# A change to a kernel

A Trainium2 kernel in raw Bass. Each change is traced through the code before it is run; then its result is given, and at the end why.

## The inputs

From the reference program:

~~~python
kernel_name = 'mk_flamingo_gated_d2_seqx_r8_19c38b'
~~~

The reference program's inputs, by name, type and shape:

~~~text
x: float32 [8, 128, 512]
ctx_4096: float32 [8, 128, 512]
mask_1x1xSxS2_ff0: float32 [1, 1, 128, 128]
g_xattn: float32 [2]
g_ffn: float32 [2]
L0_xattn_q_proj_w: float32 [4096, 512]
L0_xattn_k_proj_w: float32 [1024, 512]
L0_xattn_v_proj_w: float32 [1024, 512]
L0_xattn_o_proj_w: float32 [512, 4096]
L0_xattn_q_norm_w: float32 [128]
L0_xattn_k_norm_w: float32 [128]
L0_ffn_up: float32 [16, 32, 128]
L0_ffn_down: float32 [16, 128, 32]
L0_ffn_perm: int32 [512]
L1_xattn_Wt: float32 [128, 128]
L1_xattn_Wp: float32 [128, 128]
L1_xattn_Wg: float32 [128, 128]
L1_xattn_Wz: float32 [128, 16]
L1_xattn_gn_w: float32 [128]
L1_xattn_gn_b: float32 [128]
L1_ffn_gate_w: float32 [8, 512]
L1_ffn_gate_b: float32 [8]
L1_ffn_expert_w: float32 [8, 512, 512]
L1_ffn_expert_b: float32 [8, 512]
~~~

## The kernel

This version passes the check below. Parts that the changes do not touch are left out, as marked.

~~~python
from contextlib import ExitStack
import concourse.bass as bass
from concourse.bass import IndirectOffsetOnAxis
from concourse import mybir
F32 = mybir.dt.float32
F32R = mybir.dt.float32r
I32 = mybir.dt.int32
ALU = mybir.AluOpType
ACT = mybir.ActivationFunctionType
LN_EXP_SET = "natural_log_exp_and_others"
AX_X = mybir.AxisListType.X
P = 128
B = 8
HB = B // 2
D = 512
KT = D // P
T = B * P
HG = 4
G = 8
UNITS = G * B
E = 8
FH = 16
FD = D // FH
HALF = 512
EPS = 1e-5
EXTRA = B - 1
TILES = E + EXTRA
ROW = D + 4
RSTD, SHIFT, TOKEN = D, D + 1, D + 2
# ... lines 30 to 36 stand in the diff
THIRDS = ((0, HB), (HB, HB + 2), (HB + 2, B))
def reached(eng, sem, value):
    if not (isinstance(value, int) and value <= 0):
        eng.wait_ge(sem, value)
def per_block(col, n):
    return col.unsqueeze(2).to_broadcast([P, col.shape[1], n])
def blocks(ap, k=HG):
    return ap.rearrange("p (k n) -> p k n", k=k)
def newton_rsqrt(eng, sem, count, half, seed, tmp, out, three_halves):
# ... lines 46 to 49 left out
    eng.tensor_tensor(tmp, three_halves[:, 0:tmp.shape[1]], tmp, ALU.subtract).then_inc(sem, 1)
# ... lines 51 to 77 left out
    def sb(self, name, shape, dt=F32):
        return self.ctx.enter_context(self.nc.sbuf_tensor(name, shape, dt))
    def sem(self, name):
        self.sems.append(self.nc.alloc_semaphore(name))
        return self.sems[-1]
# ... lines 83 to 85 left out
def project_kv(nc, d, s):
    with ExitStack() as ctx:
# ... lines 88 to 105 left out
        rstd = m.sb("k_rstd", [P, 2, HG])
# ... lines 107 to 119 left out
        w_hi_done, w_lo_done = m.sem("kvw_hi_done"), m.sem("kvw_lo_done")
# ... lines 121 to 242 left out
        def _(dve):
            dve.memset(s.eps[:, :], EPS).then_inc(s.eps_set, 1)
            def split_w(w, kts):
                for kt in kts:
                    if w == 0:
                        dve.wait_ge(first_ld[kt], 32)
                    else:
                        dve.wait_ge(w_ld[w % 2], 16 * ((w + 1) // 2))
                    if w >= 2:
                        dve.wait_ge(kv_done, B * (w - 1))
                    dve.tensor_copy(w_hi[:, w % 2, kt, :], w_raw[:, w % 2, kt, :]).then_inc(w_hi_done, 1)
                    dve.wait_ge(w_hi_done, KT * w + kt + 1)
                    dve.tensor_tensor(w_lo[:, w % 2, kt, :], w_raw[:, w % 2, kt, :],
                                      w_hi[:, w % 2, kt, :].bitcast(F32), ALU.subtract).then_inc(w_lo_done, 1)
# ... lines 257 to 347 left out
def attention(nc, d, s, block):
    with ExitStack() as ctx:
# ... lines 350 to 371 left out
        rstd = m.sb("q_rstd", [P, 2, HG])
# ... lines 373 to 404 left out
        def run(eng, stages):
            def step(g, odd, b):
                for stage, ahead in stages:
                    u = 8 * g + b + ahead
                    if not isinstance(u, int) or 0 <= u < UNITS:
                        stage(u, (b + ahead) % B, g + (b + ahead) // B, (odd + (b + ahead) // B) % 2)
            for b in range(2, B):
                step(-1, 1, b)
            for b in range(B):
                step(0, 0, b)
            with eng.Fori(0, (G - 2) // 2) as r:
                for b in range(B):
                    step(2 * r + 1, 1, b)
                for b in range(B):
                    step(2 * r + 2, 0, b)
            for b in range(B):
                step(G - 1, 1, b)
            for b in range(4):
                step(G, 0, b)
        @block.sync
        def _(sp):
            def loads(g):
# ... lines 427 to 441 left out
                v_half(1)
# ... lines 443 to 461 stand in the diff
            sp.wait_ge(o_done, UNITS)
# ... lines 463 to 468 stand in the diff
                act.activation(oT_hi[:, :], oT_ps[:, :], ACT.Copy).then_inc(oT_hi_done, 1)
# ... lines 470 to 476 left out
            def qT_copy(u, b, g, odd):
                act.wait_ge(qT_done, u + 1)
                reached(act, s_done, u - 1)
                act.activation(qT_sb[:, b % 2, :], qT_ps[:, :], ACT.Copy).then_inc(qT_copied, 1)
            def pT_split(u, b, g, odd):
                act.wait_ge(pT_done, u + 1)
                reached(act, pv_done, u)
                act.activation(pT_hi[:, :], pT_ps[:, :], ACT.Copy).then_inc(pT_hi_done, 1)
            def wq_split(kt):
                def stage(u, b, g, odd):
# ... lines 487 to 490 left out
                    act.activation(wq_hi[odd][:, kt, :], wq_raw[:, kt, :], ACT.Copy).then_inc(wq_hi_done, 1)
                return stage
            def wo_split(h):
                def stage(u, b, g, odd):
# ... lines 495 to 498 left out
                    act.activation(wo_hi[odd][:, h, :], wo_raw[:, h, :], ACT.Copy).then_inc(wo_hi_done, 1)
                return stage
            def v_split(u, b, g, odd):
                reached(act, v_ld[b // 4], 16 * g)
                reached(act, pv_done, u - 3)
                act.activation(v_hi[:, b % 4, :], v_raw[:, b, :], ACT.Copy).then_inc(v_hi_done, 1)
            def q_stats(u, b, g, odd):
# ... lines 506 to 515 left out
                act.activation(seed[:, b % 2, :], lnss[:, b % 2, :], ACT.Exp, scale=-0.5).then_inc(seed_done, 1)
            def seed_ln2(u, b, g, odd):
                if after(u, b, g, HB - 1):
                    act.wait_ge(xval_done, 1)
                    act.activation(s.xtmp[:, 0:HB], s.xval[:, 0:HB], ACT.Ln, scale=2.0).then_inc(xln_ln, 1)
                    act.wait_ge(xln_ln, 1)
# ... lines 522 to 528 stand in the diff
                            .then_inc(xT_copied[1], 1)
            def copy_z(*bs):
                for n in bs:
                    act.wait_ge(s.z_done, n + 1)
                    act.activation(s.z[:, n, :], z_ps[n][:, :], ACT.Copy).then_inc(s.z_copied[1], 1)
# ... lines 534 to 546 left out
        def _(pool):
# ... lines 548 to 563 left out
            def wo_split(h):
                def stage(u, b, g, odd):
# ... lines 566 to 568 left out
                    pool.tensor_tensor(wo_lo[odd][:, h, :], wo_raw[:, h, :], wo_hi[odd][:, h, :].bitcast(F32),
                                       ALU.subtract).then_inc(wo_lo_done, 1)
                return stage
            def q_rstd(u, b, g, odd):
# ... lines 573 to 576 left out
                newton_rsqrt(pool, newton, 3 * u, val[:, b % 2, :], seed[:, b % 2, :], tmp[:, b % 2, :],
                             rstd[:, b % 2, :], s.c15).then_inc(rstd_done, 1)
            def normalise_x(n):
                pool.tensor_scalar(xln2[:, n, :], s.x[:, n, :], mv[:, n, 0:1], s.xrstd[:, n:n + 1],
                                   ALU.subtract, ALU.mult).then_inc(xln_done[0], 1)
# ... lines 582 to 591 left out
            run(pool, [(v_split, 2), (normalize, 0), (q_rstd, 2), (rstd_ln2, -3)]
                + [(wq_split(kt), 7 - kt) for kt in range(KT)] + [(wo_split(h), 4 - h) for h in range(HG)])
# ... lines 594 to 606 stand in the diff
                    .then_inc(oT_lo_done, 1)
            def mask_max(u, b, g, odd):
                dve.wait_ge(s_done, u + 1)
                reached(dve, pT_done, u - 1)
                dve.tensor_tensor(blocks(p_sb[:, b % 2, :]), blocks(s_ps[:, :]),
                                  mask[:, :].unsqueeze(1).to_broadcast([P, HG, P]), ALU.add).then_inc(masked, 1)
# ... lines 613 to 620 left out
            def q_scale(u, b, g, odd):
                dve.wait_ge(rstd_done, u + 1)
                reached(dve, qT_done, u - 1)
                dve.tensor_tensor(blocks(q_sb[:, b % 2, :]), blocks(q_ps[b % 2][:, :]),
                                  per_block(rstd[:, b % 2, :], P), ALU.mult).then_inc(q_scaled, 1)
# ... lines 626 to 633 left out
            def accumulate(u, b, g, odd):
                dve.wait_ge(o_done, u + 1)
                reached(dve, acc_done, u)
                dve.scalar_tensor_tensor(out=s.x[:, b, :], in0=o_ps[b % 2][:, :], scalar=s.tgates[:, 0:1],
                                         in1=s.x[:, b, :], op0=ALU.mult, op1=ALU.add).then_inc(acc_done, 1)
            def x_stats(u, b, g, odd):
                if isinstance(g, int) and g == G - 1:
                    dve.wait_ge(acc_done, u + 1)
                    layernorm_stats(dve, s, b, x_step, 2 * b).then_inc(x_step, 1)
                    if b % HB == HB - 1:
# ... lines 644 to 650 stand in the diff
            def normalise_ln2(u, b, g, odd):
                if after(u, b, g, HB - 1):
# ... lines 653 to 655 left out
                    for n in (2, 3):
                        dve.tensor_scalar(xln2[:, n, :], s.x[:, n, :], mv[:, n, 0:1], s.xrstd[:, n:n + 1],
                                          ALU.subtract, ALU.mult).then_inc(xln_done[1], 1)
# ... lines 659 to 749 left out
def middle(nc, d, s, block):
    with ExitStack() as ctx:
# ... lines 752 to 784 left out
        res_done, ctx_scaled, centred = m.sem("res_done"), m.sem("ctx_scaled"), m.sem("centred")
        s.res_done, s.centred, s.row_done, s.p_done, s.att_done = res_done, centred, row_done, p_done, att_done
# ... lines 787 to 790 left out
        y_ps, p_ps, sm_ps = [s.ps[i] for i in (0, 2, 3)], [s.ps[i] for i in (4, 5, 0, 2)], s.ps[1]
# ... lines 792 to 807 left out
        def _(sp):
# ... lines 809 to 818 left out
            for c, (lo, hi) in enumerate(THIRDS):
# ... lines 820 to 822 left out
            for e in (6, 7):
                sp.dma_start(s.exp_w[:, e, :, :], d.exp_w[e]).then_inc(s.exp_ld[e // 2], 16)
# ... lines 825 to 832 stand in the diff
                act.wait_ge(z_done, b + 1)
                act.activation(s.z[:, b, :], z_ps[b][:, :], ACT.Copy).then_inc(z_copied[1], 1)
            copy_z(4)
            act.wait_ge(xval_done, 2)
            act.activation(xtmp[:, H1], xval[:, H1], ACT.Ln, scale=2.0).then_inc(xln_ln, 1)
            act.wait_ge(xln_ln, 2)
            act.activation(xseed[:, H1], xtmp[:, H1], ACT.Exp, scale=-0.5).then_inc(xseed_done, 1)
            def normalise2(b):
                act.activation(xln2[:, b, :], s.x[:, b, :], ACT.Identity, bias=xshift[:, b:b + 1],
                               scale=xrstd[:, b:b + 1]).then_inc(xln_done[2], 1)
# ... lines 843 to 846 left out
            def copy_g(b):
                act.wait_ge(g_done, b + 1)
                act.activation(s.g[:, b, :], g_ps[b % 2][:, :], ACT.Copy).then_inc(g_copied, 1)
            def seed3(c):
                cols = slice(*THIRDS[c])
                act.wait_ge(xval3_done, c + 1)
                act.activation(xtmp[:, cols], xval[:, cols], ACT.Ln, scale=2.0).then_inc(xln3_ln, 1)
                act.wait_ge(xln3_ln, c + 1)
                act.activation(xseed[:, cols], xtmp[:, cols], ACT.Exp, scale=-0.5).then_inc(xseed3_done, 1)
            def normalise3(c):
                act.wait_ge(xshift3_done, c + 1)
                for b in range(*THIRDS[c]):
                    reached(act, p_done, b - HB + 1)
                    act.activation(xln[:, b % HB, :], s.x[:, b, :], ACT.Identity, bias=xshift[:, b:b + 1],
                                   scale=xrstd[:, b:b + 1]).then_inc(xln3_done, 1)
# ... lines 862 to 895 left out
        def _(pool):
# ... lines 897 to 906 left out
            def rstd3(c):
                cols = slice(*THIRDS[c])
# ... lines 909 to 944 left out
        def _(dve):
# ... lines 946 to 979 left out
            def update_x(b):
# ... lines 981 to 983 left out
                return dve.scalar_tensor_tensor(out=s.x[:, b, :], in0=y_ps[b % 3][:, :], scalar=s.tgates[:, 2:3],
                                                in1=s.x[:, b, :], op0=ALU.mult, op1=ALU.add)
            def shift(c):
                dve.wait_ge(xrstd3_done, c + 1)
                negated_shift(dve, s, slice(*THIRDS[c]), xrstd, xshift).then_inc(xshift3_done, 1)
# ... lines 989 to 995 stand in the diff
            dve.wait_ge(zmv_done, B)
            dve.wait_ge(dev_step, 1)
            dve.tensor_tensor(dev[:, :], s.zmv[:, :, 0], s.gmean[:, :], ALU.subtract).then_inc(dev_step, 1)
# ... lines 999 to 1002 left out
            dve.tensor_tensor(dev[:, :], dev[:, :], s.zmv[:, :, 1], ALU.add).then_inc(dev_step, 1)
# ... lines 1004 to 1006 left out
            for b in range(B):
# ... lines 1008 to 1012 left out
                dve.tensor_tensor_reduce(out=prod[:, b % 2, :], in0=p_ps[b % 4][:, :], in1=s.g[:, b, :],
                                         scale=1.0, scalar=0.0, op0=ALU.mult, op1=ALU.add,
                                         accum_out=row[:, b:b + 1]).then_inc(row_done, 1)
            dve.wait_ge(gvar_done, 1)
            dve.tensor_copy(s.gvar[:, :], sm_ps[:, 256:256 + B]).then_inc(gvar_copied, 1)
# ... lines 1018 to 1031 left out
        def _(pe):
# ... lines 1033 to 1093 left out
            pe.wait_ge(yT_copied, PACKS)
            for b in range(HB):
                transpose_y(b)
            pe.wait_ge(zmv_done, B)
# ... lines 1098 to 1104 stand in the diff
            transpose_y(4)
            transpose_y(5)
# ... lines 1107 to 1115 left out
            pe.matmul(sm_ps[:, 256:256 + B], s.group_mean[:, :], dev[:, :], start=True, stop=True).then_inc(gvar_done, 1)
# ... lines 1117 to 1120 left out
def experts(nc, d, s, block):
    with ExitStack() as ctx:
        m = Mem(nc, ctx)
        mv, xval, xrow = s.mv, s.xval, s.xrow
# ... lines 1125 to 1127 left out
        hot, hot_sum = m.sb("hot", [P, B, E]), m.sb("hot_sum", [P, 2, E])
        place, pos = m.sb("place", [P, B, E]), m.sb("pos", [P, B])
        pos_i = m.sb("pos_i", [P, B], I32)
        fuller, tiles = m.sb("fuller", [P, E, EXTRA]), m.sb("tiles", [P, E])
        below, end = m.sb("below", [P, E, E]), m.sb("end", [P, E])
# ... lines 1133 to 1142 stand in the diff
        gate_step, hot_done, hot_summed = m.sem("gate_step"), m.sem("hot_done"), m.sem("hot_summed")
        first_done, place_step, pos_summed = m.sem("first_done"), m.sem("place_step"), m.sem("pos_summed")
        rank_done, count_done, pos_done = m.sem("rank_done"), m.sem("count_done"), m.sem("pos_done")
        list_step, tile_done = m.sem("list_step"), m.sem("tile_done")
# ... lines 1147 to 1164 stand in the diff
            for i in range(-first, TILES + last):
                for stage, ahead in stages:
                    if 0 <= i + ahead < TILES:
                        stage(i + ahead)
# ... lines 1169 to 1174 stand in the diff
                if t >= SLOTS:
                    sp.wait_ge(stored[slot], 16 * (t // SLOTS))
                if t < E:
                    rows = d.sorted_x[ORDER[t], 0:P, :]
                else:
                    if t == E:
                        sp.wait_ge(tile_done, 2)
                    row = sp.value_load(row_i[0:1, t - E:t - E + 1], min_val=P, max_val=E * T - P)
                    rows = d.sorted_rows[bass.ds(row, P), :]
                sp.dma_start(xs[:, slot, :], rows).then_inc(xs_ld[slot], 16)
            for i in range(SLOTS):
                sp.wait_ge(stored[i], 16 * len(range(i, TILES, SLOTS)))
        @block.scalar
        def _(act):
            def seed(c):
                cols = slice(c * HB, (c + 1) * HB)
                act.wait_ge(xval_done, c + 1)
                act.activation(xtmp[:, cols], xval[:, cols], ACT.Ln, scale=2.0).then_inc(xln_ln, 1)
                act.wait_ge(xln_ln, c + 1)
# ... lines 1194 to 1227 stand in the diff
            def split_x(t):
                act.wait_ge(xsT_done, t + 1)
# ... lines 1230 to 1244 stand in the diff
                newton_rsqrt(pool, newton, 3 * c, xval[:, cols], xseed[:, cols], xtmp[:, cols], xrow[:, cols, RSTD],
                             s.c15).then_inc(xrstd_done, 1)
            def scatter(c):
                pool.wait_ge(xshift_done, c + 1)
                pool.wait_ge(pos_done, c + 1)
# ... lines 1250 to 1290 stand in the diff
            def update(b):
                dve.wait_ge(s.res_done, b + 1)
# ... lines 1293 to 1302 stand in the diff
                dve.bn_aggr(mv[:, b, :], s.bn[:, b, :]).then_inc(mv_done, 1)
            def shift(c):
                dve.wait_ge(xrstd_done, c + 1)
                cols = slice(c * HB, (c + 1) * HB)
                dve.scalar_tensor_tensor(out=xrow[:, cols, SHIFT], in0=mv[:, cols, 0], scalar=-1.0, in1=xrow[:, cols, RSTD],
# ... lines 1308 to 1314 stand in the diff
                dve.wait_ge(gate_step, n + 1)
                dve.tensor_tensor(logit[:, cols, :], logit[:, cols, :], over(s.gate_b[:, :]), ALU.add).then_inc(gate_step, 1)
                dve.wait_ge(gate_step, n + 2)
                dve.tensor_reduce(top[:, cols], logit[:, cols, :], axis=AX_X, op=ALU.max).then_inc(gate_step, 1)
                dve.wait_ge(gate_step, n + 3)
                dve.tensor_tensor(cand[:, cols, :], logit[:, cols, :], per_block(top[:, cols], E), ALU.is_lt)\
                    .then_inc(gate_step, 1)
                dve.wait_ge(gate_step, n + 4)
                dve.scalar_tensor_tensor(out=cand[:, cols, :], in0=cand[:, cols, :], scalar=float(E),
                                         in1=over(s.eid[:, :]), op0=ALU.mult, op1=ALU.add).then_inc(gate_step, 1)
                dve.wait_ge(gate_step, n + 5)
                dve.tensor_reduce(first[:, cols], cand[:, cols, :], axis=AX_X, op=ALU.min).then_inc(first_done, 1)
# ... lines 1327 to 1332 left out
            def position(c):
                cols = slice(c * HB, (c + 1) * HB)
                dve.wait_ge(rank_done, c + 1)
                dve.tensor_tensor(place[:, cols, :], rank_ps[c][:, 0:HB * E].rearrange("p (b e) -> p b e", b=HB),
                                  over(s.base[:, :]), ALU.add).then_inc(place_step, 1)
# ... lines 1338 to 1347 left out
            def list_tiles():
                dve.wait_ge(count_done, 1)
                dve.tensor_tensor(fuller[:, :, :], per_block(count_ps[:, 0:E], EXTRA),
                                  s.steps[:, :].unsqueeze(1).to_broadcast([P, E, EXTRA]), ALU.is_gt).then_inc(list_step, 1)
                dve.wait_ge(list_step, 1)
                dve.tensor_reduce(tiles[:, :], fuller[:, :, :], axis=AX_X, op=ALU.add).then_inc(list_step, 1)
                dve.wait_ge(list_step, 2)
                dve.tensor_tensor(below[:, :, :], s.upto[:, :, :], tiles[:, :].unsqueeze(1).to_broadcast([P, E, E]),
                                  ALU.mult).then_inc(list_step, 1)
                dve.wait_ge(list_step, 3)
                dve.tensor_reduce(end[:, :], below[:, :, :], axis=AX_X, op=ALU.add).then_inc(list_step, 1)
                dve.wait_ge(list_step, 4)
                dve.tensor_tensor(past[:, :, 0:E - 1], per_block(s.eid[:, 0:EXTRA], E - 1),
                                  end[:, 0:E - 1].unsqueeze(1).to_broadcast([P, EXTRA, E - 1]), ALU.is_ge).then_inc(list_step, 1)
                dve.wait_ge(list_step, 5)
                dve.tensor_reduce(tile_e[:, :], past[:, :, 0:E - 1], axis=AX_X, op=ALU.add).then_inc(list_step, 1)
                dve.tensor_tensor(past[:, :, 0:E - 1], past[:, :, 0:E - 1],
                                  tiles[:, 0:E - 1].unsqueeze(1).to_broadcast([P, EXTRA, E - 1]), ALU.mult).then_inc(list_step, 1)
                dve.wait_ge(list_step, 7)
                dve.tensor_reduce(begin[:, :], past[:, :, 0:E - 1], axis=AX_X, op=ALU.add).then_inc(list_step, 1)
                dve.tensor_copy(tile_i[:, :], tile_e[:, :]).then_inc(tile_done, 1)
                dve.scalar_tensor_tensor(out=tile_row[:, :], in0=tile_e[:, :], scalar=float(T), in1=s.extra_row[:, :],
                                         op0=ALU.mult, op1=ALU.add).then_inc(list_step, 1)
                dve.wait_ge(list_step, 9)
                dve.scalar_tensor_tensor(out=tile_row[:, :], in0=begin[:, :], scalar=-float(P), in1=tile_row[:, :],
# ... lines 1373 to 1384 stand in the diff
            dve.wait_ge(s.a_done, 1)
            dve.wait_ge(s.centred, B)
            update(0)
            update(1)
            stats(0)
# ... lines 1390 to 1397 left out
            aggregate(3)
            half_var(0)
            update(4)
            update(5)
            stats(4)
# ... lines 1403 to 1421 stand in the diff
                                  ALU.subtract).then_inc(xsT_lo_done, 1)
# ... lines 1423 to 1462 stand in the diff
                of = lambda n: hot[:, c * HB:c * HB + n, :].rearrange("p b e -> p (b e)")
                pe.matmul(rank_ps[c][:, cols(0)], s.rows_before[:, :], of(HB), start=True, stop=False)
# ... lines 1465 to 1473 stand in the diff
            pe.wait_ge(hot_summed, 2)
            pe.matmul(count_ps[:, 0:E], s.ones[:, :], hot_sum[:, 0, :], start=True, stop=False)
            pe.matmul(count_ps[:, 0:E], s.ones[:, :], hot_sum[:, 1, :], start=False, stop=True).then_inc(count_done, 1)
            def transpose_tile(t):
                pe.wait_ge(xn_done, t + 1)
# ... lines 1479 to 1482 left out
            def multiply(t):
                pe.wait_ge(xsT_lo_done, t + 1)
                reached(pe, res_done, t - 2)
                if t < E:
                    e = ORDER[t]
                else:
                    if t == E:
# ... lines 1490 to 1505 stand in the diff
            run([(transpose_tile, 1), (multiply, 0)])
class Names:
    pass
def flamingo(nc, a, out):
# ... lines 1510 to 1515 left out
    d.ident, d.qw, d.kw, d.mask = a["ident"], a["q_norm"], a["k_norm"], a["mask"]
    d.g_xattn, d.g_ffn = a["g_xattn"].to_broadcast([P, 2]), a["g_ffn"].to_broadcast([P, 2])
    d.wq, d.wo = a["wq_l"], a["wo_l"]
    d.perm_col = a["perm_col"]
    d.up, d.down = a["up_l"], a["down_l"]
# ... lines 1521 to 1530 stand in the diff
                for c, (lo, hi) in enumerate(THIRDS)]
    d.sorted_x = nc.dram_tensor("sorted_x", (E, T, ROW), F32, kind="Internal").ap()
    d.sorted_rows = d.sorted_x.rearrange("e t n -> (e t) n")
    d.out_rows = out.rearrange("b t n -> (b t) n")
    d.v_scr = nc.dram_tensor("v_scr", (G, P, B, P), F32, kind="Internal").ap()
    with ExitStack() as ctx:
# ... lines 1537 to 1539 left out
        s.ps = [s.pairs[i // 2][:, i % 2, :] for i in range(8)]
        m.sb("arena", [P, ARENA // 4])
        arena = nc.sbuf_base - ARENA
        s.at = lambda name, shape, kb, dt=F32: nc.alloc_sbuf_tensor_at(name, shape, dt, offset=arena + 1024 * kb)
# ... lines 1544 to 1551 left out
        s.exp_w, s.exp_ld = s.at("exp_w", [P, E, KT, D], 80), [m.sem(f"exp_ld{i}") for i in range(E // 2)]
        s.ew_hi, s.ew_lo = s.at("ew_hi", [P, E, KT, D], 16, F32R), s.at("ew_lo", [P, E, KT, D], 80, F32R)
        s.xs = s.at("xs", [P, SLOTS, ROW], 0)
        s.ident = m.sb("ident_sb", [P, P])
        s.gates, s.tgates = m.sb("gates", [P, 4]), m.sb("tgates", [P, 4])
# ... lines 1557 to 1562 left out
        s.up, s.down = m.sb("up", [P, KT, P]), m.sb("down", [P, D])
# ... lines 1564 to 1577 stand in the diff
        s.xseed2_done, s.xnewton2, s.xrstd2_done = m.sem("xseed2_done"), m.sem("xnewton2"), m.sem("xrstd2_done")
        s.xln2_done, s.xT2_done = [m.sem(f"xln2_done{i}") for i in range(3)], m.sem("xT2_done")
        s.xT2_copied = [m.sem(f"xT2_copied{i}") for i in range(2)]
        with ExitStack() as stage:
# ... lines 1582 to 1589 left out
            s.xrow = m.sb("xrow", [P, B, ROW])
            m.sb("side", [P, SIDE // 4])
# ... lines 1592 to 1598 stand in the diff
def kernel(**inputs):
    import numpy as np
    import concourse.bacc as bacc
    from concourse.bass_utils import run_bass_kernel_spmd
    i = {k: np.asarray(v) for k, v in inputs.items()}
# ... lines 1604 to 1607 left out
    arrays = {
# ... lines 1609 to 1630 left out
        "gate_b": i["L1_ffn_gate_b"].reshape(1, E),
        "exp_w_l": i["L1_ffn_expert_w"].reshape(E, D, KT, P).transpose(0, 3, 2, 1),
        "exp_b": i["L1_ffn_expert_b"],
        "ident": np.eye(P, dtype=np.float32),
# ... lines 1635 to 1640 stand in the diff
        "group_mean": np.kron(np.eye(8), np.full((16, 16), 1 / 16)).astype(np.float32),
    }
    arrays = {k: np.ascontiguousarray(v) for k, v in arrays.items()}
    nc = bacc.Bacc("TRN2", target_bir_lowering=False, num_devices=1)
    aps = {k: nc.dram_tensor(f"in_{k}", v.shape, mybir.dt.from_np(v.dtype), kind="ExternalInput").ap()
# ... lines 1646 to 1650 left out
~~~

## The check

Each version is built for the chip and then run in the instruction-level simulator with its race detector on. The run must end, and the outputs must be finite and agree with the reference within bounds. A version can fail by a data race, a semaphore race, a deadlock, NaN or inf, wrong values, a read of memory that it has not written, or a refusal by the build. The simulator fills memory that was never written with NaN and refuses most reads of bytes that still belong to an earlier tile.

## Change 1, to the kernel above

~~~diff
--- before.py
+++ after.py
@@ -30,7 +30,7 @@
 ORDER = (6, 7, 4, 5, 0, 1, 2, 3)
 SLOTS = 6
 NOWHERE = 1e9
-GATE_LOADS = 8
+GATE_LOADS = 9
 ARENA, SIDE = 144 * 1024, 28 * 1024
 QTOK = 2 * P
 HALVES = ((0, HB), (HB, B))
@@ -443,19 +443,21 @@
                 kT_half(1)
                 fill(g)
             def fill(e):
-                sp.dma_start(d.sorted_x[e].rearrange("(k p) n -> p k n", p=P),
-                             s.empty[:, :].unsqueeze(1).to_broadcast([P, B, ROW])).then_inc(s.filled, 16)
+                sp.dma_start(d.sorted_x[e].rearrange("(p k) n -> p (k n)", p=P), d.empty).then_inc(s.filled, 16)
             for q in range(2):
                 sp.wait_ge(s.v_stored[q], 16 * B)
-            sp.wait_ge(s.empty_set, 2)
             fill(0)
+            sp.dma_start(s.exp_b[:, :], d.exp_b).then_inc(s.exp_b_ld, 16)
             loads(1)
             with sp.Fori(2, G) as g:
                 loads(g)
             for dst, src in ((s.gate_w[:, :, :], d.gate_w), (s.gate_b[:, :], d.gate_b), (s.eid[:, :], d.eid),
                              (s.rows_before[:, :], d.rows_before), (s.upto[:, :, :], d.upto), (s.base[:, :], d.base),
-                             (s.extra_row[:, :], d.extra_row), (s.token[:, :], d.token)):
+                             (s.extra_row[:, :], d.extra_row), (s.token[:, :], d.token), (s.fold[:, :], d.fold)):
                 sp.dma_start(dst, src).then_inc(s.gate_ld, 16)
+            sp.wait_ge(s.exp_b_split, 2)
+            sp.dma_start(d.exp_b2[0], s.exp_b_hi[:, :].bitcast(F32)).then_inc(s.exp_b_stored, 16)
+            sp.dma_start(d.exp_b2[1], s.exp_b_lo[:, :].bitcast(F32)).then_inc(s.exp_b_stored, 16)
             sp.wait_ge(q_done, 8 * G - 8)
             sp.wait_ge(o_done, 8 * G - 8)
             sp.dma_start(s.ctx_nat[:, :, :], d.ctx).then_inc(s.ctx_nat_ld, 16)
@@ -463,6 +465,8 @@
         @block.scalar
         def _(act):
             act.wait_ge(qeps_set, 1)
+            act.wait_ge(s.exp_b_ld, 16)
+            act.activation(s.exp_b_hi[:, :], s.exp_b[:, :], ACT.Copy).then_inc(s.exp_b_split, 1)
             def oT_split(u, b, g, odd):
                 act.wait_ge(pv_done, u + 1)
                 reached(act, o_done, u)
@@ -522,7 +526,7 @@
                     act.activation(s.xseed[:, 0:HB], s.xtmp[:, 0:HB], ACT.Exp, scale=-0.5).then_inc(xseed_done, 1)
             def copy_xT(u, b, g, odd):
                 if after(u, b, g, HB - 1):
-                    act.wait_ge(s.filled, 16 * E)
+                    act.wait_ge(s.exp_b_stored, 32)
                     for n in (0, 1):
                         act.wait_ge(xT_done, n + 1)
                         act.activation(s.xT2[:, :, n * P:(n + 1) * P], blocks(xT_ps[n][:, :]), ACT.Copy)\
@@ -594,13 +598,16 @@
         @block.vector
         def _(dve):
             dve.memset(qeps[:, :], P * EPS).then_inc(qeps_set, 1)
-            dve.memset(s.empty[:, 0:D], 0.0).then_inc(s.empty_set, 1)
-            dve.memset(s.empty[:, D:ROW], NOWHERE).then_inc(s.empty_set, 1)
             dve.memset(s.ones[:, :], 1.0).then_inc(s.ones_set, 1)
+            dve.wait_ge(s.ones_set, 1)
+            dve.tensor_copy(s.ones_r[:, :], s.ones[0:2, :]).then_inc(s.ones_set, 1)
             for k in range(EXTRA):
                 dve.memset(s.steps[:, k:k + 1], float(P * (k + 1))).then_inc(s.ones_set, 1)
             dve.wait_ge(mT_done, 1)
             dve.tensor_copy(s.mT[:, :], oT_ps[:, 0:P]).then_inc(mT_copied, 1)
+            dve.wait_ge(s.exp_b_split, 1)
+            dve.tensor_tensor(s.exp_b_lo[:, :], s.exp_b[:, :], s.exp_b_hi[:, :].bitcast(F32), ALU.subtract)\
+                .then_inc(s.exp_b_split, 1)
             def oT_split(u, b, g, odd):
                 dve.wait_ge(oT_hi_done, u + 1)
                 dve.tensor_tensor(oT_lo[:, :], oT_ps[:, :], oT_hi[:, :].bitcast(F32), ALU.subtract)\
@@ -644,7 +651,7 @@
                         layernorm_var(dve, s, x_step, 2 * (b + 1), slice(b + 1 - HB, b + 1)).then_inc(xval_done, 1)
             def copy_xT(u, b, g, odd):
                 if after(u, b, g, HB - 1):
-                    dve.wait_ge(s.filled, 16 * E)
+                    dve.wait_ge(s.exp_b_stored, 32)
                     for n in (2, 3):
                         dve.wait_ge(xT_done, n + 1)
                         dve.tensor_copy(s.xT2[:, :, n * P:(n + 1) * P], blocks(xT_ps[n][:, :])).then_inc(xT_copied[0], 1)
@@ -825,8 +832,6 @@
             sp.wait_ge(y_done, B)
             for e in (4, 5, 0, 1, 2, 3):
                 sp.dma_start(s.exp_w[:, e, :, :], d.exp_w[e]).then_inc(s.exp_ld[e // 2], 16)
-            sp.wait_ge(res_done, B)
-            sp.dma_start(s.exp_b[:, :, :], d.exp_b).then_inc(s.exp_b_ld, 16)
         @block.scalar
         def _(act):
             def copy_z(b):
@@ -989,7 +994,7 @@
             updates_with_stats(dve, s, update_x, x_done, bn_done, mv_done, xval3_done, THIRDS[:1])
             dve.wait_ge(gmean_done, 1)
             dve.wait_ge(s.gate_ld, 16 * GATE_LOADS)
-            dve.scalar_tensor_tensor(out=s.gate_c[:, :, :], in0=sm_ps[:, 320:320 + E].unsqueeze(1).to_broadcast([P, KT, E]),
+            dve.scalar_tensor_tensor(out=s.gate_c[:, :, 0:E], in0=sm_ps[:, 320:320 + E].unsqueeze(1).to_broadcast([P, KT, E]),
                                      scalar=-1.0 / D, in1=s.gate_w[:, :, :], op0=ALU.mult, op1=ALU.add)\
                 .then_inc(s.gate_centred, 1)
             dve.tensor_copy(s.gmean[:, :], sm_ps[:, 0:B]).then_inc(dev_step, 1)
@@ -1098,7 +1103,7 @@
             pe.wait_ge(s.gate_ld, 16 * GATE_LOADS)
             pe.wait_ge(s.ones_set, 1)
             for kt in range(KT):
-                pe.matmul(sm_ps[:, 320:320 + E], s.ones[:, :], s.gate_w[:, kt, :], start=(kt == 0), stop=(kt == KT - 1))
+                pe.matmul(sm_ps[:, 320:320 + E], s.ones[:, :], s.gate_w[:, kt, 0:E], start=(kt == 0), stop=(kt == KT - 1))
             pe.matmul(sm_ps[:, 0:B], s.group_mean[:, :], s.zmv[:, :, 0], start=True, stop=True).then_inc(gmean_done, 1)
             for b in range(2, 6):
                 g_product(b)
@@ -1133,10 +1138,10 @@
         past, begin = m.sb("past", [P, EXTRA, E]), m.sb("begin", [P, EXTRA])
         tile_e, tile_row = m.sb("tile_e", [P, EXTRA]), m.sb("tile_row", [P, EXTRA])
         tile_i, row_i = m.sb("tile_i", [P, EXTRA], I32), m.sb("row_i", [P, EXTRA], I32)
-        x3T = s.xn
+        x3T, gateT = s.x3T, m.sb("gateT", [P, 2, HALF])
         xs, xn, xsT_hi, xsT_lo = s.xs, s.xn, s.xsT_hi, s.xsT_lo
         x3_done, bn_done, mv_done = m.sem("x3_done"), m.sem("bn4_done"), m.sem("mv4_done")
-        scaled_z, x3_pool = m.sem("scaled_z"), m.sem("x3_pool_done")
+        gateT_done, gateT_copied = m.sem("gateT_done"), m.sem("gateT_copied")
         xval_done, xln_ln, xseed_done = m.sem("xval4_done"), m.sem("xln4_ln"), m.sem("xseed4_done")
         newton, xrstd_done, xshift_done = m.sem("newton4"), m.sem("xrstd4_done"), m.sem("xshift4_done")
         x3T_done, x3T_copied, logit_done = m.sem("x3T_done"), m.sem("x3T_copied"), m.sem("logit_done")
@@ -1147,18 +1152,15 @@
         scattered, xs_ld = m.sem("scattered"), [m.sem(f"xs_ld{i}") for i in range(SLOTS)]
         xn_done, xsT_done = m.sem("xn_done"), m.sem("xsT_done")
         xsT_hi_done, xsT_lo_done = m.sem("xsT_hi_done"), m.sem("xsT_lo_done")
-        w_hi_done, w_lo_done = m.sem("ew_hi_done"), [m.sem("ew_lo_dve_done"), m.sem("ew_lo_pool_done")]
-        bias_scaled, biased = m.sem("bias_scaled"), m.sem("biased")
+        w_hi_done, w_lo_done = m.sem("ew_hi_done"), m.sem("ew_lo_done")
+        exp_b_ld = m.sem("exp_b2_ld")
         y_done, res_done = m.sem("ey_done"), m.sem("eres_done")
         stored = [m.sem(f"stored{i}") for i in range(SLOTS)]
-        x3T_ps, logit_ps, rank_ps = [s.ps[i] for i in (2, 3)], (s.ps[7], s.ps[6]), (s.ps[1], s.ps[0])
+        x3T_ps, logit_ps = [s.ps[i] for i in (2, 3, 4, 5)], (s.ps[1], s.ps[0])
+        gateT_ps = rank_ps = s.ps[6:8]
         xsT_ps, y_ps = [s.ps[i] for i in (4, 5)], [s.ps[i] for i in (0, 2, 3)]
         count_ps = s.ps[1]
-        BY_POOL = ()
-        LO_POOL = (3,)
-        LO_DVE = tuple(kt for kt in range(KT) if kt not in LO_POOL)
-        def static_expert(t):
-            return ORDER[t] if t < E else None
+        READY = 4
         def run(stages):
             last = max(-ahead for _, ahead in stages)
             first = max(ahead for _, ahead in stages)
@@ -1169,6 +1171,8 @@
         @block.sync
         def _(sp):
             sp.wait_ge(s.recycled, 1)
+            sp.wait_ge(logit_done, 2)
+            sp.dma_start(s.exp_b2[:, :, :].bitcast(F32), d.exp_b2).then_inc(exp_b_ld, 16)
             sp.wait_ge(scattered, 16 * B)
             for t in range(TILES):
                 slot = t % SLOTS
@@ -1194,34 +1198,31 @@
                 act.activation(xseed[:, cols], xtmp[:, cols], ACT.Exp, scale=-0.5).then_inc(xseed_done, 1)
             def copy_x3T(b):
                 act.wait_ge(x3T_done, b + 1)
-                reached(act, logit_done, b - 1)
-                act.activation(x3T[:, b % 2, :], x3T_ps[b % 2][:, :], ACT.Copy).then_inc(x3T_copied, 1)
+                act.activation(x3T[b // HB][:, :, b % HB * P:(b % HB + 1) * P], blocks(x3T_ps[b % 4][:, :]), ACT.Copy)\
+                    .then_inc(x3T_copied, 1)
+            def copy_gateT(c):
+                act.wait_ge(gateT_done, c + 1)
+                act.activation(gateT[:, c, :], gateT_ps[c][:, :], ACT.Copy).then_inc(gateT_copied, 1)
             def split_w(n):
                 e = ORDER[n]
                 act.wait_ge(s.exp_ld[e // 2], 32)
                 for kt in range(KT):
                     act.activation(s.ew_hi[:, e, kt, :], s.exp_w[:, e, kt, :], ACT.Copy).then_inc(w_hi_done, 1)
             act.wait_ge(s.recycled, 1)
-            act.wait_ge(s.a_done, 1)
-            for b in BY_POOL:
-                act.activation(s.z[:, b, :], s.z[:, b, :], ACT.Identity, scale=s.a_col[:, b:b + 1]).then_inc(scaled_z, 1)
-            split_w(0)
-            copy_x3T(0)
-            copy_x3T(1)
-            copy_x3T(2)
-            copy_x3T(3)
+            act.wait_ge(s.res_done, B)
+            for b in range(HB):
+                copy_x3T(b)
             seed(0)
-            copy_x3T(4)
-            copy_x3T(5)
-            copy_x3T(6)
-            copy_x3T(7)
+            copy_gateT(0)
+            for b in range(HB, B):
+                copy_x3T(b)
             seed(1)
-            split_w(1)
+            copy_gateT(1)
+            for n in range(READY):
+                split_w(n)
             def normalise(t):
                 slot = t % SLOTS
                 act.wait_ge(xs_ld[slot], 16 * (t // SLOTS + 1))
-                if t == 0:
-                    act.wait_ge(logit_done, B)
                 reached(act, xsT_done, t - 1)
                 act.activation(xn[:, t % 2, :], xs[:, slot, 0:D], ACT.Identity, bias=xs[:, slot, SHIFT:SHIFT + 1],
                                scale=xs[:, slot, RSTD:RSTD + 1]).then_inc(xn_done, 1)
@@ -1230,15 +1231,11 @@
                 reached(act, y_done, t - 1)
                 act.activation(xsT_hi[:, t % 2, :], xsT_ps[t % 2][:, :], ACT.Copy).then_inc(xsT_hi_done, 1)
             def split_next_w(t):
-                if 2 <= t < E:
+                if READY <= t < E:
                     split_w(t)
-            run([(split_x, 1), (normalise, 2), (split_next_w, 2)])
+            run([(split_x, 1), (normalise, 2), (split_next_w, 3)])
         @block.gpsimd
         def _(pool):
-            pool.wait_ge(s.centred, B)
-            for i, b in enumerate(BY_POOL):
-                pool.wait_ge(scaled_z, i + 1)
-                pool.tensor_tensor(xrow[:, b, 0:D], s.x[:, b, :], s.z[:, b, :], ALU.add).then_inc(x3_pool, 1)
             def rstd(c):
                 cols = slice(c * HB, (c + 1) * HB)
                 pool.wait_ge(xseed_done, c + 1)
@@ -1250,41 +1247,20 @@
                 for b in range(c * HB, (c + 1) * HB):
                     pool.indirect_dma_start(out=d.sorted_rows, out_offset=IndirectOffsetOnAxis(ap=pos_i[:, b:b + 1], axis=0),
                                             in_=xrow[:, b, :], in_offset=None).then_inc(scattered, 16)
-            def split_w(n, kts):
-                e = ORDER[n]
-                for kt in kts:
-                    pool.wait_ge(w_hi_done, KT * n + kt + 1)
-                    pool.tensor_tensor(s.ew_lo[:, e, kt, :], s.exp_w[:, e, kt, :], s.ew_hi[:, e, kt, :].bitcast(F32),
-                                       ALU.subtract).then_inc(w_lo_done[1], 1)
-            split_w(0, (0, 1))
             rstd(0)
-            split_w(0, (2, 3))
-            rstd(1)
             pool.wait_ge(s.filled, 16 * E)
             pool.wait_ge(s.token_set, 2)
             scatter(0)
-            pool.wait_ge(s.exp_b_ld, 16)
+            rstd(1)
             scatter(1)
-            pool.tensor_scalar(s.exp_b[:, :, :], s.exp_b[:, :, :], s.tgates[:, 3:4], None, ALU.mult).then_inc(bias_scaled, 1)
-            def add_bias(t):
-                slot = t % SLOTS
-                if t == 0:
-                    pool.wait_ge(bias_scaled, 1)
-                pool.wait_ge(xn_done, t + 1)
-                e = ORDER[t] if t < E else pool.value_load(tile_i[0:1, t - E:t - E + 1], min_val=0, max_val=E - 1)
-                pool.tensor_tensor(xs[:, slot, 0:D], xs[:, slot, 0:D], s.exp_b[:, e, :], ALU.add).then_inc(biased, 1)
             def store(t):
                 slot = t % SLOTS
                 pool.wait_ge(res_done, t + 1)
                 pool.indirect_dma_start(out=d.out_rows, in_=xs[:, slot, 0:D], in_offset=None,
                                         out_offset=IndirectOffsetOnAxis(ap=xs[:, slot, TOKEN:TOKEN + 1].bitcast(I32), axis=0),
                                         bounds_check=T - 1, oob_is_err=False).then_inc(stored[slot], 16)
-            def split_next_w(t):
-                if 1 <= t < E:
-                    split_w(t, LO_POOL)
-                if t == E:
-                    pool.wait_ge(tile_done, 2)
-            run([(split_next_w, 1), (add_bias, 0), (store, -1)])
+            for t in range(TILES):
+                store(t)
         @block.vector
         def _(dve):
             over = lambda ap, n=HB: ap.unsqueeze(1).to_broadcast([P, n, E])
@@ -1293,10 +1269,7 @@
                 dve.scalar_tensor_tensor(out=xrow[:, b, 0:D], in0=s.z[:, b, :], scalar=s.a_col[:, b:b + 1],
                                          in1=s.x[:, b, :], op0=ALU.mult, op1=ALU.add).then_inc(x3_done, 1)
             def stats(b):
-                if b in BY_POOL:
-                    dve.wait_ge(x3_pool, BY_POOL.index(b) + 1)
-                else:
-                    dve.wait_ge(x3_done, b + 1 - sum(q < b for q in BY_POOL))
+                dve.wait_ge(x3_done, b + 1)
                 dve.bn_stats(s.bn[:, b, :], xrow[:, b, 0:D]).then_inc(bn_done, 1)
             def aggregate(b):
                 dve.wait_ge(bn_done, b + 1)
@@ -1308,7 +1281,7 @@
                                          op0=ALU.mult, op1=ALU.mult).then_inc(xshift_done, 1)
             def choose(c):
                 cols, n = slice(c * HB, (c + 1) * HB), 5 * c
-                dve.wait_ge(logit_done, HB * (c + 1))
+                dve.wait_ge(logit_done, c + 1)
                 dve.wait_ge(xrstd_done, c + 1)
                 dve.tensor_tensor(logit[:, cols, :], logit_ps[c][:, 0:HB * E].rearrange("p (b e) -> p b e", b=HB),
                                   xrow[:, cols, RSTD:RSTD + 1].to_broadcast([P, HB, E]), ALU.mult).then_inc(gate_step, 1)
@@ -1373,12 +1346,12 @@
                                          op0=ALU.mult, op1=ALU.add).then_inc(list_step, 1)
                 dve.wait_ge(list_step, 10)
                 dve.tensor_copy(row_i[:, :], tile_row[:, :]).then_inc(tile_done, 1)
-            def split_w(n, kts):
+            def split_w(n):
                 e = ORDER[n]
-                for kt in kts:
+                for kt in range(KT):
                     dve.wait_ge(w_hi_done, KT * n + kt + 1)
                     dve.tensor_tensor(s.ew_lo[:, e, kt, :], s.exp_w[:, e, kt, :], s.ew_hi[:, e, kt, :].bitcast(F32),
-                                      ALU.subtract).then_inc(w_lo_done[0], 1)
+                                      ALU.subtract).then_inc(w_lo_done, 1)
             dve.wait_ge(s.recycled, 1)
             dve.memset(xrow[:, :, TOKEN + 1], 0.0).then_inc(s.token_set, 1)
             dve.tensor_copy(xrow[:, :, TOKEN].bitcast(I32), s.token[:, :]).then_inc(s.token_set, 1)
@@ -1403,19 +1376,22 @@
             update(6)
             aggregate(4)
             stats(5)
+            update(7)
+            aggregate(5)
+            stats(6)
             shift(0)
-            aggregate(5)
-            update(7)
-            stats(6)
             choose(0)
+            aggregate(6)
             stats(7)
-            aggregate(6)
             aggregate(7)
             half_var(1)
             position(0)
             shift(1)
             choose(1)
             position(1)
+            list_tiles()
+            for n in range(READY):
+                split_w(n)
             def split_x(t):
                 dve.wait_ge(xsT_hi_done, t + 1)
                 dve.tensor_tensor(xsT_lo[:, t % 2, :], xsT_ps[t % 2][:, :], xsT_hi[:, t % 2, :].bitcast(F32),
@@ -1423,40 +1399,45 @@
             def add_y(t):
                 slot = t % SLOTS
                 dve.wait_ge(y_done, t + 1)
-                dve.wait_ge(biased, t + 1)
                 dve.scalar_tensor_tensor(out=xs[:, slot, 0:D], in0=y_ps[t % 3][:, :], scalar=s.tgates[:, 3:4],
                                          in1=xs[:, slot, 0:D], op0=ALU.mult, op1=ALU.add).then_inc(res_done, 1)
             def split_next_w(t):
-                if t == 0:
-                    list_tiles()
-                if 1 <= t < E:
-                    split_w(t, LO_DVE)
-            run([(split_x, 1), (add_y, -1), (split_next_w, 1)])
+                if READY <= t < E:
+                    split_w(t)
+            run([(split_x, 1), (add_y, -1), (split_next_w, 2)])
         @block.tensor
         def _(pe):
             def transpose_x3(b):
-                if b in BY_POOL:
-                    pe.wait_ge(x3_pool, BY_POOL.index(b) + 1)
-                else:
-                    pe.wait_ge(x3_done, b + 1 - sum(q < b for q in BY_POOL))
-                reached(pe, x3T_copied, b - 1)
+                pe.wait_ge(x3_done, b + 1)
+                reached(pe, x3T_copied, b - 3)
                 for kt in range(KT):
-                    last = pe.transpose(x3T_ps[b % 2][:, kt * P:(kt + 1) * P], xrow[:, b, kt * P:(kt + 1) * P], s.ident[:, :])
+                    last = pe.transpose(x3T_ps[b % 4][:, kt * P:(kt + 1) * P], xrow[:, b, kt * P:(kt + 1) * P], s.ident[:, :])
                 last.then_inc(x3T_done, 1)
-            def gates(b):
-                pe.wait_ge(x3T_copied, b + 1)
+            def gates(c):
+                pe.wait_ge(x3T_copied, HB * (c + 1))
                 for kt in range(KT):
-                    last = pe.matmul(logit_ps[b // HB][:, b % HB * E:(b % HB + 1) * E], x3T[:, b % 2, kt * P:(kt + 1) * P],
-                                     s.gate_c[:, kt, :], start=(kt == 0), stop=(kt == KT - 1))
+                    last = pe.matmul(gateT_ps[c][32 * kt:32 * kt + 32, :], s.gate_c[:, kt, :], x3T[c][:, kt, :],
+                                     start=True, stop=True)
+                last.then_inc(gateT_done, 1)
+            def logits(c):
+                pe.wait_ge(gateT_copied, c + 1)
+                for b in range(HB):
+                    last = pe.matmul(logit_ps[c][:, b * E:(b + 1) * E], gateT[:, c, b * P:(b + 1) * P], s.fold[:, :],
+                                     start=True, stop=True)
                 last.then_inc(logit_done, 1)
             pe.wait_ge(s.recycled, 1)
             pe.wait_ge(s.gate_centred, 1)
             pe.wait_ge(s.row_done, B)
-            for b in range(B):
+            for b in range(HB):
                 transpose_x3(b)
-                if b:
-                    gates(b - 1)
-            gates(B - 1)
+            gates(0)
+            transpose_x3(4)
+            transpose_x3(5)
+            logits(0)
+            transpose_x3(6)
+            transpose_x3(7)
+            gates(1)
+            logits(1)
             def ranks(c):
                 pe.wait_ge(hot_done, c + 1)
                 cols = lambda k: slice(k * E, HB * E)
@@ -1465,9 +1446,8 @@
                 for k in range(1, HB):
                     last = pe.matmul(rank_ps[c][:, cols(k)], s.ones[:, :], of(HB - k), start=False, stop=(c == 0 and k == HB - 1))
                 if c:
-                    for k in range(HB):
-                        last = pe.matmul(rank_ps[c][:, k * E:(k + 1) * E], s.ones[:, :], hot_sum[:, 0, :],
-                                         start=False, stop=(k == HB - 1))
+                    last = pe.matmul(rank_ps[c][:, cols(0)], s.ones[:, :], hot_sum[:, 0, :].unsqueeze(1).to_broadcast([P, HB, E]),
+                                     start=False, stop=True)
                 last.then_inc(rank_done, 1)
             ranks(0)
             ranks(1)
@@ -1490,16 +1470,14 @@
                         pe.wait_ge(tile_done, 1)
                     e = pe.value_load(tile_i[0:1, t - E:t - E + 1], min_val=0, max_val=E - 1)
                 out = y_ps[t % 3][:, :]
+                if t == 0:
+                    pe.wait_ge(exp_b_ld, 16)
+                pe.matmul(out, s.ones_r[:, :], s.exp_b2[:, e, :], start=True, stop=False)
                 for kt in range(KT):
-                    if t == 0:
-                        pe.wait_ge(w_lo_done[1], kt + 1)
-                    elif t < E:
-                        if kt in LO_POOL:
-                            pe.wait_ge(w_lo_done[1], KT + len(LO_POOL) * (t - 1) + LO_POOL.index(kt) + 1)
-                        else:
-                            pe.wait_ge(w_lo_done[0], len(LO_DVE) * (t - 1) + LO_DVE.index(kt) + 1)
+                    if t < E:
+                        pe.wait_ge(w_lo_done, KT * t + kt + 1)
                     cols = slice(kt * P, (kt + 1) * P)
-                    pe.matmul(out, xsT_hi[:, t % 2, cols], s.ew_hi[:, e, kt, :], start=(kt == 0), stop=False)
+                    pe.matmul(out, xsT_hi[:, t % 2, cols], s.ew_hi[:, e, kt, :], start=False, stop=False)
                     pe.matmul(out, xsT_lo[:, t % 2, cols], s.ew_hi[:, e, kt, :], start=False, stop=False)
                     last = pe.matmul(out, xsT_hi[:, t % 2, cols], s.ew_lo[:, e, kt, :], start=False, stop=(kt == KT - 1))
                 last.then_inc(y_done, 1)
@@ -1521,10 +1499,12 @@
     d.wt, d.wzT, d.wgT, d.wpT = a["wt"], a["wzT"], a["wgT"], a["wpT"]
     d.group_mean, d.gn_w, d.gn_b = a["group_mean"], a["gn_w"], a["gn_b"]
     d.gate_w, d.gate_b = a["gate_w_l"], a["gate_b"].to_broadcast([P, E])
+    d.fold, d.empty = a["fold"], a["empty"].rearrange("(p k) n -> p (k n)", p=P)
+    d.exp_b2 = nc.dram_tensor("exp_b2", (2, E, D), F32, kind="Internal").ap()
     d.eid, d.base = a["iota"].to_broadcast([P, E]), a["base"].to_broadcast([P, E])
     d.extra_row, d.token = a["extra_row"].to_broadcast([P, EXTRA]), a["token"]
     d.rows_before, d.upto = a["rows_before"], a["upto"].to_broadcast([P, E, E])
-    d.exp_b, d.exp_w = a["exp_b"].unsqueeze(0).to_broadcast([P, E, D]), a["exp_w_l"]
+    d.exp_b, d.exp_w = a["exp_b"], a["exp_w_l"]
     d.kT_scr = nc.dram_tensor("kT_scr", (G, P, T), F32, kind="Internal").ap()
     d.xT_scr = [nc.dram_tensor(f"xT_scr{c}", (D, HALF), F32, kind="Internal").ap() for c in range(2)]
     d.yT_scr = [nc.dram_tensor(f"yT_scr{c}", (D, (hi - lo) * P), F32, kind="Internal").ap()
@@ -1564,14 +1544,18 @@
         s.gn_w, s.gn_b, s.tw, s.tb = (m.sb(n, [P, 1]) for n in ("gn_w", "gn_b", "tw", "tb"))
         s.zmv, s.gmean, s.gvar = m.sb("zmv", [P, B, 2]), m.sb("gmean", [P, B]), m.sb("gvar", [P, B])
         s.nmean, s.a_col = m.sb("nmean", [P, B]), m.sb("a_col", [P, B])
-        s.gate_w, s.gate_c, s.gate_b = m.sb("gate_w", [P, KT, E]), m.sb("gate_c", [P, KT, E]), m.sb("gate_b", [P, E])
+        s.gate_w, s.gate_c, s.gate_b = m.sb("gate_w", [P, KT, E]), m.sb("gate_c", [P, KT, P // KT]), m.sb("gate_b", [P, E])
         s.eid, s.base, s.extra_row = m.sb("eid", [P, E]), m.sb("base", [P, E]), m.sb("extra_row", [P, EXTRA])
         s.token = m.sb("token", [P, B], I32)
         s.rows_before, s.upto = m.sb("rows_before", [P, P]), m.sb("upto", [P, E, E])
-        s.ones, s.steps, s.empty = m.sb("ones", [P, P]), m.sb("steps", [P, EXTRA]), s.at("empty", [P, ROW], 112)
+        s.ones, s.steps, s.fold = m.sb("ones", [P, P]), m.sb("steps", [P, EXTRA]), m.sb("fold", [P, E])
+        s.ones_r = m.sb("ones_r", [2, P], F32R)
+        s.exp_b = s.at("exp_b", [E, D], 112)
+        s.exp_b_hi, s.exp_b_lo = s.at("exp_b_hi", [E, D], 114, F32R), s.at("exp_b_lo", [E, D], 116, F32R)
         s.recycled_flag, s.recycled = m.sb("recycled_flag", [P, 1]), m.sem("recycled")
         s.gate_ld, s.gate_centred, s.a_done, s.token_set = m.sem("gate_ld"), m.sem("gate_centred"), m.sem("a_done"), m.sem("token_set")
-        s.empty_set, s.filled, s.ones_set, s.exp_b_ld = m.sem("empty_set"), m.sem("filled"), m.sem("ones_set"), m.sem("exp_b_ld")
+        s.filled, s.ones_set, s.exp_b_ld = m.sem("filled"), m.sem("ones_set"), m.sem("exp_b_ld")
+        s.exp_b_split, s.exp_b_stored = m.sem("exp_b_split"), m.sem("exp_b_stored")
         s.ctx_nat_ld = m.sem("ctx_nat_ld")
         s.mid_ld, s.z_done, s.z_copied = m.sem("mid_ld"), m.sem("z_done"), [m.sem(f"z_copied{i}") for i in range(2)]
         s.mT_copied, s.xval2_done, s.xln2_ln = m.sem("mT_copied"), m.sem("xval2_done"), m.sem("xln2_ln")
@@ -1592,7 +1576,8 @@
             side = nc.sbuf_base - SIDE
             beside = lambda name, shape, kb, dt=F32: nc.alloc_sbuf_tensor_at(name, shape, dt, offset=side + 1024 * kb)
             s.ctx_res, s.xln3, s.prod = beside("ctx_res", [P, B, D], 0), beside("xln3", [P, HB, D], 16), beside("prod", [P, 2, D], 24)
-            s.exp_b, s.xn = beside("exp_b", [P, E, D], 0), beside("xn", [P, 2, D], 24)
+            s.exp_b2, s.xn = beside("exp_b2", [2, E, D], 0, F32R), beside("xn", [P, 2, D], 24)
+            s.x3T = [beside(f"x3T{c}", [P, KT, HALF], 8 * c) for c in range(2)]
             s.xsT_hi, s.xsT_lo = beside("xsT_hi", [P, 2, D], 16, F32R), beside("xsT_lo", [P, 2, D], 20, F32R)
             middle(nc, d, s, block)
             experts(nc, d, s, block)
@@ -1635,6 +1620,8 @@
         "iota": np.arange(E, dtype=np.float32).reshape(1, E),
         "base": (T * np.arange(E, dtype=np.float32)).reshape(1, E),
         "extra_row": (P * np.arange(1, B, dtype=np.float32)).reshape(1, EXTRA),
+        "fold": np.tile(np.eye(P // KT, E, dtype=np.float32), (KT, 1)),
+        "empty": np.concatenate([np.zeros((T, D), np.float32), np.full((T, ROW - D), NOWHERE, np.float32)], 1),
         "token": np.arange(T, dtype=np.int32).reshape(B, P).T,
         "rows_before": np.triu(np.ones((P, P), np.float32), 1),
         "upto": np.tril(np.ones((E, E), np.float32)).reshape(1, E, E),
~~~

### Trace

1. The hunks in order.
- `GATE_LOADS` goes 8→9.
- SP: `fill` copies DRAM to DRAM from `d.empty`; it loads `s.exp_b`, adds `s.fold` to the gate loads, and stores hi and lo to `d.exp_b2`.
- ACT and DVE: `exp_b` is split into `exp_b_hi` and `exp_b_lo`, counted on `exp_b_split`. `ones_r` is written. The `empty` memsets go. `copy_xT` waits on `exp_b_stored` instead of `filled`.
- Middle: the late `exp_b` load goes. The gate centring writes `s.gate_c[:, :, 0:E]`.
- Experts: `x3T` moves to side bytes 0–16 KiB, `gateT` is new, and banks 2–5, 1/0 and 6/7 are reassigned. ACT, Pool, DVE and PE orders change. `add_bias` becomes a two-row matmul.
- Allocation: `gate_c` becomes `[P, KT, P // KT]`. `fold`, `ones_r`, `exp_b*`, `exp_b2` and `x3T` are added.
- Host: `fold` and `empty` are added.

2. Gate loads. The tuple has nine entries, each incrementing `gate_ld` by 16, and the waits are for `16 * GATE_LOADS` = 144. The counts agree, so DVE and PE both see `fold` landed.

3. Fill. `d.sorted_x[e]` is 1024 × 516, viewed as 128 × (8·516); `d.empty` has the same view. Zeros occupy D columns and NOWHERE the last four, as the memsets did. Is dropping the `filled` wait in `copy_xT` a hole? That wait kept `s.empty` alive as a DMA source, and the source is now DRAM. Pool still has `pool.wait_ge(s.filled, 16 * E)` before `scatter(0)`, which orders the rows.

4. Bias split. `exp_b` is loaded with +16. ACT waits for 16, writes hi and increments to 1; DVE waits for 1, writes lo and increments to 2; SP waits for 2 and stores both. Can DVE's own increment meet its own wait? No: it comes after the wait, so only ACT's can. Two stores give 32 on `exp_b_stored`, the value waited for on ACT and DVE. The arena bytes are 112–118 KiB. Expert 4 of `exp_w` starts at 80 + 4·8 = 112 KiB, and its load waits for `y_done` in the middle, beyond the `copy_xT` waits. Earlier tenants of 114–118 KiB are in lines left out.

5. `ones_r`. DVE waits for `ones_set` 1 after its own memset, then copies `s.ones[0:2, :]` into a `[2, P]` F32R tensor. PE reads it only in `multiply`, long after DVE's later signals. The wait on the memset is the one the Trainium skill's VectorE page asks for in a same-engine read after write.

6. The centred gate weights. The allocation is `m.sb("gate_c", [P, KT, P // KT])`, that is 128 × 4 × 32. The only printed writer is `dve.scalar_tensor_tensor(out=s.gate_c[:, :, 0:E], ...)`, columns 0–7 of each 32. The reader is new: `pe.matmul(gateT_ps[c][32 * kt:32 * kt + 32, :], s.gate_c[:, kt, :], x3T[c][:, kt, :], start=True, stop=True)`. It loads all 32 columns as the stationary operand. Who writes columns 8–31? The changed lines contain no memset of `gate_c`. The older tensor was only E wide, so its same instruction covered it whole. The DMA loads name `gate_w`, still `[P, KT, E]`, and never `gate_c`.

7. Could another tensor have filled those bytes? `gate_c` comes from `m.sb` in the outer context, outside the arena and side regions that `s.at` and `beside` overlay. Nothing printed aliases it. So the first trip, c = 0, kt = 0, reads 24 columns per partition that hold the simulator's NaN fill. Output rows 8–31, 40–63, 72–95 and 104–127 of bank 6 become NaN.

8. Does the fold hide it? `fold` is `np.tile(np.eye(P // KT, E), (KT, 1))`, zero in rows 8–31 of each block. `logits` contracts over all 128 partitions of `gateT`, and zero times NaN is NaN, so all logits would be poisoned. The zero rows do not save the change.

9. PSUM quadrants of the gate matmuls. Each kt writes its own quadrant at start partition 0, 32, 64 or 96. The Trainium skill's PSUM page clears written bits by bank and quadrant, so `start=True` four times does no harm. `logits` writes disjoint columns, each group one matmul long.

10. Bank reuse. `x3T_ps` rotates over 2–5; `transpose_x3(4)` waits for `x3T_copied` 1, freeing bank 2, and `transpose_x3(7)` for 4. `rank_ps` reuses 6/7 after `hot_done`, which follows `choose`, `logit_done` and `gateT_copied`. `count_ps` shares bank 1 with `logit_ps[0]`, but `hot_summed` 2 comes after `choose(0)` has read it.

11. Deadlock. Pool runs `scatter(0)` before `rstd(1)`. `scatter(0)` needs `pos_done` 1, hence `rank_done` 1, hence PE past `logits(1)`, hence `copy_gateT(1)` on ACT, which follows `seed(1)`, which needs `xval_done` 2. DVE gives that in `half_var(1)`, before `position(0)`. `shift(1)`, which needs `rstd(1)`, comes after `position(0)`. No cycle appears.

12. `exp_b2` occupies side 0–16 KiB over `x3T`. Its load waits for `logit_done` 2, after `gates(1)` has read `x3T[1]`. PE waits for `exp_b_ld` 16 before the bias matmul. That matmul contracts two partitions of F32R operands, opens the group, and every later one has `start=False`. Side byte 24 KiB, `xn`, is now separate from `x3T`, so the dropped `logit_done` wait in `normalise` is not missed.

13. Weight counts. ACT and DVE split four experts up front, then t = 4…7. PE waits for `KT * t + kt + 1`; for t = 7, kt = 3 that is 32 = 8·4. The counts agree.

14. Weighing. Most of the rearrangement holds. The stationary operand of `gates(0)` includes 24 of 32 columns that no printed line writes, on every schedule, and it is met at the first gate matmul. The failure should be the read of unwritten memory itself; if the simulator lets that read through, the same fault would appear as NaN in the logits.

Verdict before the run: it reads memory that it has not written, or goes out of bounds (chance of passing: 5 in 100).

### Result

The version read memory that it had not written, or went out of bounds.

~~~text
RuntimeError: Attempt to read data for sbuf tensor gate_c (id: 53) accessed memory that's partially uninitialized
~~~

## Trying a fix

Step 6 found it: the message's `gate_c`, id 53, is that step's tensor, and "partially uninitialized" is its columns 8–31. A zero fill before the centring mends it, keeping the 32-column trip; here it is given its own `gate_centred` count. `fold` and `ones_r` show no like gap.

~~~diff
--- before.py
+++ after.py
@@ -602,4 +602,5 @@
             dve.wait_ge(s.ones_set, 1)
             dve.tensor_copy(s.ones_r[:, :], s.ones[0:2, :]).then_inc(s.ones_set, 1)
+            dve.memset(s.gate_c[:, :, E:P // KT], 0.0).then_inc(s.gate_centred, 1)
             for k in range(EXTRA):
                 dve.memset(s.steps[:, k:k + 1], float(P * (k + 1))).then_inc(s.ones_set, 1)
@@ -995,4 +996,5 @@
             dve.wait_ge(gmean_done, 1)
             dve.wait_ge(s.gate_ld, 16 * GATE_LOADS)
+            dve.wait_ge(s.gate_centred, 1)
             dve.scalar_tensor_tensor(out=s.gate_c[:, :, 0:E], in0=sm_ps[:, 320:320 + E].unsqueeze(1).to_broadcast([P, KT, E]),
                                      scalar=-1.0 / D, in1=s.gate_w[:, :, :], op0=ALU.mult, op1=ALU.add)\
@@ -1427,5 +1429,5 @@
                 last.then_inc(logit_done, 1)
             pe.wait_ge(s.recycled, 1)
-            pe.wait_ge(s.gate_centred, 1)
+            pe.wait_ge(s.gate_centred, 2)
             pe.wait_ge(s.row_done, B)
             for b in range(HB):
~~~

The memset covers columns 8–31 and the centring columns 0–7, so all 32 are written. DVE waits for count 1 before its second increment, and PE waits for 2, which counts both writers. No space is added. A left-out waiter on `gate_centred` would be upset, which is unlikely. The larger risk is a fault after the first gate matmul, such as in the bias matmul or bank reuse, that the stop hid. Chance of passing: 77 in 100.

The patched version passed the check.

The pass confirms that the pad was the fault and that no later fault failed this check; the version was not run on a chip. The patch cures the fault and keeps the change whole. DVE's wait for `gate_centred` 1 is more order than the bytes need: columns 8–31 and 0–7 are disjoint, and PE's count of 2 covers both writes. No run tested that wait alone. A fill beside the centring is another place. That no left-out line waits on `gate_centred` was a guess about lines not printed; the pass shows only that no such wait failed this check.

## Why change 1 failed

The check refuses a matmul's read of memory that the version has not written, and a matmul reads its whole stationary operand, whatever weight its product meets later. Before the change the tensor was `[P, KT, E]` and the centring filled it whole, so nothing needed a fill.

Whether a chip is harmed is unclear, not run. The pad columns only make `gateT` rows that `fold` multiplies by zero, so those rows vanish where they are finite, but a NaN or inf that the leftovers put in them would reach the logits.

The trace in hindsight. The forecast was right. Step 6 decided it, setting the 0–7 write against the 32-column stationary read, and step 7 ruled out an alias among the printed allocations.

The result settles the doubt that an unprinted line might have filled the pad. The NaN rows of step 7 and the NaN logits of step 8 were never reached, because the read itself was refused. Step 4 left earlier tenants of 114–118 KiB open, and steps 10 and 11 lean on left-out parts (`hot_summed`, `half_var`). The failing run does not settle the points of steps 10 and 11; the patched version keeps all these lines and passes, which closes them for the simulator only.

To carry over. When a change pads a tensor and an instruction, such as a matmul, reads it whole, check that some instruction writes the pad before that read, even where a later zero weight discards the padded rows.
